# A change to a kernel

A Trainium2 kernel in Tile for eight cores. Each change is traced through the code before it is run; then its result is given, and at the end why.

## The inputs

From the reference program:

~~~python
kernel_name = 'mk_conv_preact_d2_conv_nchw64_r2_238195'
~~~

The reference program's inputs, by name, type and shape, before any split over the cores:

~~~text
x: bfloat16 [4, 32, 128, 128]
L0_conv_W_in: bfloat16 [255, 32]
L0_conv_W_dw: bfloat16 [85, 1, 3, 3]
L0_conv_fft_weight: bfloat16 [85, 1, 1, 8, 5]
L0_conv_W_out: bfloat16 [32, 85]
L1_conv_W_in: bfloat16 [255, 32]
L1_conv_W_dw: bfloat16 [85, 1, 3, 3]
L1_conv_fft_weight: bfloat16 [85, 1, 1, 8, 5]
L1_conv_W_out: bfloat16 [32, 85]
~~~

## The kernel

This version passes the check below.

~~~python
import numpy as np
import ml_dtypes
import concourse.bass as bass
import concourse.tile as tile
from contextlib import ExitStack
from concourse import mybir
from concourse.libnrt import get_dma_mask_from_physical, logical_to_physical_core_id, PhysicalAddress
BF = mybir.dt.bfloat16
F32 = mybir.dt.float32
U32 = mybir.dt.uint32
AF = mybir.ActivationFunctionType
ALU = mybir.AluOpType
HID, DIM = 85, 32
GN_EPS = 1e-5
def input_shard_spec():
    return {"x": (("core_a", "core_b"), None, "hbm", None)}
def _dft():
    rows, widx = [], []
    hh, ww = np.meshgrid(np.arange(8), np.arange(8), indexing="ij")
    for v in range(5):
        for u in range(8):
            if v in (0, 4):
                if u > 4:
                    continue
                ids = [(u, v)] if u in (0, 4) else [(u, v), (8 - u, v)]
            else:
                ids = [(u, v)]
            ph = 2 * np.pi * (u * hh + v * ww) / 8
            c, s = np.cos(ph), np.sin(ph)
            for b in ((c,) if (v in (0, 4) and u in (0, 4)) else (c, s)):
                rows.append((b / np.linalg.norm(b)).reshape(64))
                widx.append(ids)
    F = np.array(rows)
    assert F.shape == (64, 64) and np.allclose(F @ F.T, np.eye(64))
    S = np.zeros((40, 64))
    for f, ids in enumerate(widx):
        for (u, v) in ids:
            S[u * 5 + v, f] += 1.0 / len(ids)
    return F, S
def _consts():
    F, S = _dft()
    A = np.zeros((8, 2, 8, 2, 64))
    for p in range(2):
        A[:, p, :, p, :] = F.reshape(64, 8, 8).transpose(1, 2, 0)
    A = A.reshape(128, 128)
    cb = np.zeros((128, 512))
    cb[:, 0:128] = np.eye(128)
    cb[:, 128:256] = A
    cb[:, 256:384] = A.T
    cb[0:40, 384:448] = S
    cb[0:40, 448:512] = S
    k = np.arange(128)
    cf = (k[:, None] % 32 == k[None, :] % 32).astype(np.float32) / 16384.0
    return cb.astype(ml_dtypes.bfloat16), cf
def _peer(arm, r):
    me = arm.logical
    phys = logical_to_physical_core_id(me - me % 8 + r, arm.node_id_4)
    pa = PhysicalAddress.from_phys(phys, node_id=arm.node_id_4)
    return dict(pid=pa.pnc, routing_id=pa.rid, dma_engine_mask=get_dma_mask_from_physical(arm.pa.phys, phys))
def _engines(mask):
    return bin(mask).count("1")
def kernel(tc, ins, outs):
    nc = tc.nc
    cb_np, cf_np = _consts()
    cb_d = nc.inline_tensor(cb_np, name="cb")
    cf_d = nc.inline_tensor(cf_np, name="cf")
    x, out = ins["x"], outs[0]
    ET = mybir.EngineType
    GROUPS = [list(range(8))]
    with ExitStack() as es:
        pool = es.enter_context(tc.sbuf_pool(name="c", bufs=1))
        work = es.enter_context(tc.sbuf_pool(name="w", bufs=4))
        psA = es.enter_context(tc.psum_pool(name="pa", bufs=4))
        psB = es.enter_context(tc.psum_pool(name="pb", bufs=4))
        dram = es.enter_context(tc.tile_pool(name="d", bufs=1, space=bass.MemoryType.DRAM))
        es.enter_context(tc.manual_schedule(engines={ET.PE, ET.Activation, ET.DVE}))
        XB0 = pool.tile([128, 2, 1024], BF, name="XB0")
        XP = [pool.tile([128, 18, 130], BF, name=f"XP{l}") for l in range(2)]
        XS = [pool.tile([128, 2, 2, 512], BF, name=f"XS{l}") for l in range(2)]
        XH = [pool.tile([128, 2, 2, 4, 128], BF, name=f"XH{l}") for l in range(2)]
        HX = [pool.tile([128, 128], BF, name=f"HX{l}") for l in range(2)]
        st = [pool.tile([128, 2, n], F32, name=f"st{n}") for n in (2, 4)]
        sx = [pool.tile([128, 2, n], F32, name=f"sx{n}") for n in (2, 4)]
        X2 = pool.tile([128, 4, 512], BF, name="X2")
        obuf = [dram.tile([4, DIM, 2, 4, 512], BF, name=f"obuf{q}") for q in range(4)]
        cb = pool.tile([128, 512], BF, name="cbs")
        comb = pool.tile([128, 128], F32, name="cfs")
        msk = pool.tile([128, 2], F32, name="msks")
        mhalf = pool.tile([128, 1], F32, name="mhalf")
        for kr in range(2):
            nc.sync.dma_start(out=XB0[:, kr, :], in_=x[0, :, :, :].rearrange("c (j k r) w -> k j c (r w)", j=4, k=2)[kr])
        nc.scalar.dma_start(out=cb[:], in_=cb_d[:])
        def load(l, q):
            W_in, W_dw, W_ff, W_out = (ins[f"L{l}_conv_{n}"] for n in ("W_in", "W_dw", "fft_weight", "W_out"))
            win = pool.tile([HID, 3, DIM], BF, name=f"win{l}")
            q.dma_start(out=win[:], in_=W_in[:, :].rearrange("(t o) c -> o t c", t=3))
            wdw = pool.tile([HID, 9], BF, name=f"wdw{l}")
            q.dma_start(out=wdw[:], in_=W_dw[:, :, :, :].rearrange("o u a b -> o (u a b)"))
            wff = pool.tile([HID, 40], BF, name=f"wff{l}")
            q.dma_start(out=wff[:], in_=W_ff[:, :, :, :, :].rearrange("o u t a b -> o (u t a b)"))
            wou = pool.tile([DIM, HID], BF, name=f"wou{l}")
            q.dma_start(out=wou[:], in_=W_out[:, :])
            return win, wdw, wff, wou
        raw0 = load(0, nc.scalar)
        nc.sync.dma_start(out=comb[:], in_=cf_d[:])
        rows_j = x[0, :, :, :].rearrange("c (j r) w -> r j c w", j=4)
        nc.sync.dma_start(out=XP[0][32:128, 0, 1:129], in_=rows_j[15, 0:3])
        nc.sync.dma_start(out=XP[0][0:96, 17, 1:129], in_=rows_j[0, 1:4])
        raw1 = load(1, nc.sync)
        for l in range(2):
            nc.gpsimd.memset(HX[l][:].bitcast(U32), 0)
        nc.gpsimd.memset(mhalf[:], -0.5)
        I, A, AT, E = cb[:, 0:128], cb[:, 128:256], cb[:, 256:384], cb[0:40, 384:512]
        def bank(p=None):
            return psB.tile([128, 512], F32, name="b")
        def expand(l, raw):
            win, wdw, _, _ = raw
            rep = pool.tile([HID, 3, 4, DIM], BF, name=f"rep{l}")
            nc.gpsimd.tensor_copy(out=rep[:], in_=win[:].unsqueeze(2).broadcast_to([HID, 3, 4, DIM]))
            dia = pool.tile([HID, 9, HID], BF, name=f"dia{l}")
            nc.gpsimd.tensor_tensor(out=dia[:], in0=I[0:HID, 0:HID].unsqueeze(1).broadcast_to([HID, 9, HID]),
                                    in1=wdw[:].unsqueeze(2).broadcast_to([HID, 9, HID]), op=ALU.mult)
            return rep, dia
        def weights(l, raw, exp):
            _, _, wff, wou = raw
            rep, dia = exp
            lt = [rep[:, t].rearrange("o g c -> o (g c)") for t in range(3)]
            r = {}
            pt = bank()
            for t in range(2):
                nc.tensor.matmul(pt[:, HID * t:HID * t + HID], lt[1 + t], I[0:HID, 0:HID], start=True, stop=True)
            nc.tensor.matmul(pt[0:HID, 200:200 + DIM], wou[:], I[0:DIM, 0:DIM], start=True, stop=True)
            nc.tensor.matmul(pt[0:40, 240:240 + HID], wff[:], I[0:HID, 0:HID], start=True, stop=True)
            r["wfg"] = pool.tile([128, 2, HID], F32, name=f"wfg{l}")
            nc.scalar.activation(out=r["wfg"][:], in_=pt[:, 0:2 * HID].rearrange("p (t o) -> p t o", t=2), func=AF.Copy)
            wft = pool.tile([40, HID], BF, name=f"wft{l}")
            nc.vector.tensor_copy(out=wft[:], in_=pt[0:40, 240:240 + HID])
            r["wo"] = pool.tile([HID, DIM], BF, name=f"wo{l}")
            nc.vector.tensor_copy(out=r["wo"][:], in_=pt[0:HID, 200:200 + DIM])
            r["wc"] = pool.tile([128, 9, HID], F32, name=f"wc{l}")
            for t0, n in ((0, 6), (6, 3)):
                pt = bank()
                nc.tensor.matmul(pt[:, 0:n * HID], lt[0], dia[:, t0:t0 + n].rearrange("o t k -> o (t k)"), start=True, stop=True)
                nc.scalar.activation(out=r["wc"][:, t0:t0 + n], in_=pt[:, 0:n * HID].rearrange("p (t o) -> p t o", o=HID), func=AF.Copy)
            pt = bank()
            nc.tensor.matmul(pt[:, 0:HID], E, wft[:], start=True, stop=True)
            r["wr"] = pool.tile([128, HID], F32, name=f"wr{l}")
            nc.vector.tensor_copy(out=r["wr"][:], in_=pt[:, 0:HID])
            r["dc"] = pool.tile([HID, 1], F32, name=f"dc{l}")
            nc.vector.tensor_copy(out=r["dc"][:], in_=wff[:, 0:1])
            return r
        def exchange(l, edges):
            n = 2 + 2 * l
            with tc.collective(replica_groups=GROUPS, shared_outs=[sx[l][:], HX[l][:]], sems=2, stream=f"pair{l}") as cc:
                for arm in tc.SwitchCoreId([ET.Pool]):
                    rank = arm.logical % 8
                    t = _peer(arm, rank ^ 1)
                    e = _engines(t["dma_engine_mask"])
                    if l == 0:
                        nc.gpsimd.memset(msk[:, 0:1], float(rank % 2))
                        nc.gpsimd.memset(msk[:, 1:2], float(1 - rank % 2))
                    for src, dst in edges(rank % 2):
                        cc.remote_dma(dst, src, remote_sem=cc.sems[0], **t)
                    cc.remote_dma(sx[l][:], st[l][:], remote_sem=cc.sems[1], **t)
                    cc.wait_inc(cc.sems[1], e, acquire=[sx[l][:]])
                    cc.wait_inc(cc.sems[0], len(edges(rank % 2)) * e, acquire=[HX[l][:]])
        def affine(l, w):
            n = 2 + 2 * l
            ps = bank()
            nc.tensor.matmul(ps[:, 0:2 * n], comb[:], st[l][:].rearrange("p a n -> p (a n)"), start=True, stop=False)
            nc.tensor.matmul(ps[:, 0:2 * n], comb[:], sx[l][:].rearrange("p a n -> p (a n)"), start=False, stop=True)
            m = pool.tile([128, 2], F32, name=f"mm{l}")
            nc.vector.tensor_reduce(out=m[:], in_=ps[:, 0:2 * n].rearrange("p (a n) -> p a n", a=2), axis=mybir.AxisListType.X, op=ALU.add)
            v = pool.tile([128, 2], F32, name=f"vv{l}")
            nc.vector.scalar_tensor_tensor(out=v[:, 0:1], in0=m[:, 0:1], scalar=m[:, 0:1], in1=m[:, 1:2], op0=ALU.mult, op1=ALU.subtract, reverse1=True)
            nc.vector.tensor_scalar(out=v[:, 1:2], in0=v[:, 0:1], scalar1=0.0, scalar2=GN_EPS, op0=ALU.max, op1=ALU.add)
            s = pool.tile([128, 1], F32, name=f"sc{l}")
            nc.gpsimd.tensor_tensor(out=s[:], in0=v[:, 1:2], in1=mhalf[:], op=ALU.pow)
            mhl = pool.tile([128, 2], BF, name=f"mhl{l}")
            nc.vector.tensor_scalar(out=mhl[:, 0:1], in0=m[:, 0:1], scalar1=-1.0, scalar2=None, op0=ALU.mult)
            nc.vector.scalar_tensor_tensor(out=mhl[:, 1:2], in0=m[:, 0:1], scalar=-1.0, in1=mhl[:, 0:1], op0=ALU.mult, op1=ALU.subtract)
            wg = pool.tile([128, HID], BF, name=f"wge{l}")
            nc.scalar.activation(out=wg[:], in_=w["wfg"][:, 1], func=AF.Copy, scale=s[:])
            wf = pool.tile([128, HID], BF, name=f"wfe{l}")
            nc.vector.tensor_scalar(out=wf[:], in0=w["wfg"][:, 0], scalar1=s[:], scalar2=None, op0=ALU.mult)
            wc = pool.tile([128, 9, HID], BF, name=f"wce{l}")
            nc.scalar.activation(out=wc[:, 0:4], in_=w["wc"][:, 0:4], func=AF.Copy, scale=s[:])
            nc.vector.tensor_scalar(out=wc[:, 4:9], in0=w["wc"][:, 4:9], scalar1=s[:], scalar2=None, op0=ALU.mult)
            mp = pool.tile([128, 2], F32, name=f"mp{l}")
            nc.gpsimd.tensor_tensor(out=mp[:], in0=m[:, 0:1].broadcast_to([128, 2]), in1=msk[:], op=ALU.mult)
            for i, p0, row in ((0, 0, 0), (1, 96, 17)):
                nc.gpsimd.tensor_scalar(out=XP[l][p0:p0 + 32, row, 1:129], in0=HX[l][p0:p0 + 32, :],
                                        scalar1=msk[p0:p0 + 32, i:i + 1], scalar2=mp[p0:p0 + 32, 1 - i:2 - i], op0=ALU.mult, op1=ALU.add)
            nc.gpsimd.tensor_copy(out=XP[l][:, :, 0:130:129], in_=m[:, 0:1].unsqueeze(1).broadcast_to([128, 18, 2]))
            return dict(w, wfe=wf, wge=wg, wce=wc, mhl=mhl, m=m)
        def gate_bias(l, w):
            pb = psA.tile([128, 512], F32, name="cv")
            for i in range(2):
                nc.tensor.matmul(pb[0:HID, 0:1], w["wge"][0:32, :], w["mhl"][0:32, i:i + 1], start=(i == 0), stop=(i == 1), tile_position=(0, 0))
            w["bg"] = pool.tile([HID, 1], F32, name=f"bg{l}")
            nc.vector.tensor_copy(out=w["bg"][:], in_=pb[0:HID, 0:1])
        def conv_bias(l, w):
            pb = psA.tile([128, 512], F32, name="cv")
            for i in range(2):
                nc.tensor.matmul(pb[0:HID, 0:1], w["wfe"][0:32, :], w["mhl"][0:32, i:i + 1], start=(i == 0), stop=(i == 1), tile_position=(0, 0))
            for t in range(9):
                for i in range(2):
                    nc.tensor.matmul(pb[0:HID, 1:2], w["wce"][0:32, t, :], w["mhl"][0:32, i:i + 1],
                                     start=(t == 0 and i == 0), stop=(t == 8 and i == 1), tile_position=(0, 0))
            w["bc"] = pool.tile([HID, 1], F32, name=f"bc{l}")
            pc = pool.tile([HID, 2], F32, name=f"pc{l}")
            nc.vector.tensor_copy(out=pc[:], in_=pb[0:HID, 0:2])
            nc.vector.scalar_tensor_tensor(out=w["bc"][:], in0=pc[:, 0:1], scalar=w["dc"][:], in1=pc[:, 1:2], op0=ALU.mult, op1=ALU.add)
        def transform(l, kr, hh):
            p0 = bank()
            for s in range(4):
                nc.tensor.matmul(p0[:, 128 * s:128 * s + 128], XS[l][:, kr, hh, 128 * s:128 * s + 128], I, start=True, stop=True)
            xt = work.tile([128, 4, 128], BF, name="xt")
            nc.scalar.activation(out=xt[:].rearrange("p s n -> p (s n)"), in_=p0[:], func=AF.Copy)
            p1 = bank()
            for s in range(4):
                nc.tensor.matmul(p1[:, 128 * s:128 * s + 128], xt[:, s, :], A, start=True, stop=True)
            nc.scalar.activation(out=XH[l][:, kr, hh].rearrange("p s n -> p (s n)"), in_=p1[:], func=AF.Copy)
        def mix(l, w, kr, hh):
            pts = [bank() for _ in range(4)]
            for s in range(4):
                for j in range(4):
                    nc.tensor.matmul(pts[j][:, HID * s:HID * s + HID], XH[l][32 * j:32 * j + 32, kr, hh, s, :], w["wfe"][32 * j:32 * j + 32, :],
                                     start=True, stop=True, tile_position=(32 * j, 0))
            v2 = work.tile([128, 4, 4, HID], BF, name="v2")
            for j in range(4):
                nc.vector.tensor_tensor(out=v2[:, j], in0=pts[j][:, 0:4 * HID].rearrange("p (s o) -> p s o", s=4),
                                        in1=w["wr"][:].unsqueeze(1).broadcast_to([128, 4, HID]), op=ALU.mult)
            return v2
        def gate(l, w, g, ge, pair):
            a, b = g
            pts = {j: bank() for j in pair}
            for j in pair:
                P = slice(32 * j, 32 * j + 32)
                rhs = XS[0][P, a, b, :] if l == 0 else XP[1][P, 1 + 8 * a + 4 * b:5 + 8 * a + 4 * b, 1:129]
                o = pts[j][0:HID, :] if l == 0 else pts[j][0:HID, :].rearrange("p (r w) -> p r w", w=128)
                nc.tensor.matmul(o, w["wge"][P, :], rhs, start=True, stop=True, tile_position=(32 * j, 0))
            for j in pair:
                nc.scalar.activation(out=ge[:, j, :], in_=pts[j][0:HID, :], func=AF.Gelu, bias=w["bg"][:])
        def conv(l, w, g, cvs, taps):
            a, b = g
            for t in taps:
                dy, dx = t // 3, t % 3
                for j in range(4):
                    P = slice(32 * j, 32 * j + 32)
                    if l == 0:
                        rhs = XP[0][P, 8 * a + dy:8 * a + dy + 8, 64 * b + dx:64 * b + dx + 64].rearrange("p r (s w) -> p s r w", w=16)
                        o = cvs[j][0:HID, :].rearrange("p (s r w) -> p s r w", s=4, w=16)
                    else:
                        rhs = XP[1][P, 8 * a + 4 * b + dy:8 * a + 4 * b + dy + 4, dx:dx + 128]
                        o = cvs[j][0:HID, :].rearrange("p (r w) -> p r w", w=128)
                    nc.tensor.matmul(o, w["wce"][P, t, :], rhs, start=(t == 0), stop=False, tile_position=(32 * j, 0))
        def inverse(l, w, g, cvs, v2s, ge):
            a, b = g
            fu = work.tile([HID, 4, 512], BF, name="fu")
            for j in range(4):
                if l == 0:
                    for s in range(4):
                        nc.tensor.matmul(cvs[j][0:HID, 128 * s:128 * s + 128], v2s[0][:, j, s, :], AT, start=False, stop=(s == 3))
                else:
                    o = cvs[j][0:HID, :].rearrange("p (r s w) -> p s r w", s=8, w=16)
                    for s in range(8):
                        nc.tensor.matmul(o[:, s], v2s[s // 4][:, j, s % 4, :], AT[:, 64 * b:64 * b + 64], start=False, stop=(s == 7))
                if j % 2 == 0:
                    nc.vector.scalar_tensor_tensor(out=fu[:, j, :], in0=cvs[j][0:HID, :], scalar=w["bc"][:], in1=ge[:, j, :], op0=ALU.add, op1=ALU.mult)
                else:
                    tm = work.tile([HID, 512], BF, name="tm")
                    nc.scalar.activation(out=tm[:], in_=cvs[j][0:HID, :], func=AF.Identity, bias=w["bc"][:])
                    nc.vector.tensor_tensor(out=fu[:, j, :], in0=tm[:], in1=ge[:, j, :], op=ALU.mult)
            return fu
        def wout(l, w, q, g, fu):
            a, b = g
            po = bank()
            for j in range(4):
                nc.tensor.matmul(po[32 * j:32 * j + 32, :], w["wo"][:], fu[:, j, :], start=True, stop=True, tile_position=(0, 32 * j))
            if l == 0:
                nc.vector.scalar_tensor_tensor(out=XS[1][:, a, b, :], in0=po[:], scalar=1.0, in1=XS[0][:, a, b, :], op0=ALU.mult, op1=ALU.add,
                                               accum_out=st[1][:, 0, q:q + 1])
                jk = work.tile([128, 512], BF, name="jk")
                nc.scalar.activation(out=jk[:], in_=XS[1][:, a, b, :], func=AF.Square, accum_out=st[1][:, 1, q:q + 1])
                strips = XS[1][:, a, b, :].rearrange("p (s r w) -> p r s w", s=4, w=16)
                nc.gpsimd.tensor_copy(out=XP[1][:, 1 + 8 * a:9 + 8 * a, 1 + 64 * b:65 + 64 * b].rearrange("p r (s w) -> p r s w", w=16), in_=strips)
                if a == 0:
                    nc.sync.dma_start(out=XP[1][0:96, 17, 1 + 64 * b:65 + 64 * b], in_=strips[32:128, 0])
                else:
                    nc.sync.dma_start(out=XP[1][32:128, 0, 1 + 64 * b:65 + 64 * b], in_=strips[0:96, 7])
            else:
                nc.vector.tensor_tensor(out=X2[:, q, :].rearrange("p (r w) -> p r w", w=128), in0=po[:].rearrange("p (r w) -> p r w", w=128),
                                        in1=XP[1][:, 1 + 8 * a + 4 * b:5 + 8 * a + 4 * b, 1:129], op=ALU.add)
                nc.sync.dma_start(out=out[0, :, 0:64, :].rearrange("c (j q r) w -> q j c (r w)", j=4, q=4)[q], in_=X2[:, q, :])
        G = ((0, 0), (0, 1), (1, 0), (1, 1))
        def layer(l, w, fill, tail):
            new = lambda n: work.tile([HID, 4, 512], BF, name=n)
            ge = new("ge")
            gate(l, w, G[0], ge, (0, 1))
            gate_bias_done = None
            v2 = {}
            v2[0] = mix(l, w, *G[0])
            gate(l, w, G[0], ge, (2, 3))
            if l == 1:
                v2[1] = mix(l, w, *G[1])
            conv_bias(l, w)
            prev = None
            for q, g in enumerate(G):
                nxt = q + 1 < 4
                k = q + 1 + l
                if k < 4:
                    v2[k] = mix(l, w, *G[k])
                cvs = [psA.tile([128, 512], F32, name="cv") for _ in range(4)]
                conv(l, w, g, cvs, range(0, 4))
                if nxt:
                    gn = new("ge")
                    gate(l, w, G[q + 1], gn, (0, 1))
                conv(l, w, g, cvs, range(4, 7))
                if nxt:
                    gate(l, w, G[q + 1], gn, (2, 3))
                conv(l, w, g, cvs, range(7, 9))
                fu = inverse(l, w, g, cvs, [v2[q]] if l == 0 else [v2[2 * g[0]], v2[2 * g[0] + 1]], ge)
                if prev is not None:
                    wout(l, w, q - 1, G[q - 1], prev)
                for f in fill[q]:
                    f()
                prev = fu
                if nxt:
                    ge = gn
            wout(l, w, 3, G[3], prev)
            for f in tail:
                f()
        exp0 = expand(0, raw0)
        for kr in range(2):
            jk = work.tile([128, 1024], BF, name="jq")
            nc.scalar.activation(out=jk[:], in_=XB0[:, kr, :], func=AF.Square, accum_out=st[0][:, 1, kr:kr + 1])
            nc.vector.tensor_copy(out=XS[0][:, kr].rearrange("p h (s r w) -> p r (h s) w", s=4, w=16),
                                  in_=XB0[:, kr, :].rearrange("p (r s w) -> p r s w", s=8, w=16))
            jk = work.tile([128, 1024], BF, name="jr")
            nc.vector.tensor_scalar(out=jk[:], in0=XB0[:, kr, :], scalar1=1.0, scalar2=0.0, op0=ALU.mult, op1=ALU.add, accum_out=st[0][:, 0, kr:kr + 1])
            nc.gpsimd.tensor_copy(out=XP[0][:, 1 + 8 * kr:9 + 8 * kr, 1:129], in_=XB0[:, kr, :].rearrange("p (r w) -> p r w", w=128))
        exchange(0, lambda odd: [(XB0[0:32, 0, 0:128], HX[0][96:128, :])] if odd else [(XB0[96:128, 1, 896:1024], HX[0][0:32, :])])
        w0 = weights(0, raw0, exp0)
        transform(0, 0, 0)
        transform(0, 0, 1)
        w0 = affine(0, w0)
        exp1 = expand(1, raw1)
        gate_bias(0, w0)
        box = {}
        def prep1():
            box["w"] = weights(1, raw1, exp1)
        T = lambda l, g: (lambda: transform(l, *g))
        layer(0, w0, [[T(0, G[2])], [T(0, G[3])], [prep1, T(1, G[0])], [T(1, G[1])]], [])
        def edges1(odd):
            return [(XP[1][0:32, 1, 1:129], HX[1][96:128, :])] if odd else [(XP[1][96:128, 16, 1:129], HX[1][0:32, :])]
        exchange(1, edges1)
        transform(1, *G[2])
        w1 = affine(1, box["w"])
        gate_bias(1, w1)
        transform(1, *G[3])
        layer(1, w1, [[]] * 4, [])
        with tc.collective(replica_groups=GROUPS, shared_outs=[o[:] for o in obuf], sems=4, stream="gather") as cc:
            for arm in tc.SwitchCoreId([ET.Pool]):
                rank = arm.logical % 8
                if rank:
                    t = _peer(arm, 0)
                    for q in range(4):
                        cc.remote_dma(obuf[q][rank // 2, :, rank % 2].rearrange("c j n -> j c n"), X2[:, q, :], remote_sem=cc.sems[q], **t)
                else:
                    cc.wait_entry_barrier(synchronizes=[o[:] for o in obuf])
                    tot = 0
                    for r in range(1, 8):
                        src = logical_to_physical_core_id(arm.logical + r, arm.node_id_4)
                        tot += _engines(get_dma_mask_from_physical(src, arm.pa.phys))
                    for q in range(4):
                        cc.wait_inc(cc.sems[q], tot, acquire=[obuf[q][:]])
                        dst = out[:, :, :, :].rearrange("b c (f j q r) w -> q (b c) (f j) (r w)", f=2, j=4, q=4)[q]
                        src = obuf[q][:].rearrange("b c f j n -> (b c) (f j) n")
                        nc.gpsimd.dma_start(out=dst[32:128], in_=src[32:128])
                        nc.gpsimd.dma_start(out=dst[0:32, 4:8], in_=src[0:32, 4:8])
~~~

## The check

Each version is built for the chip and then run in the instruction-level simulator with its race detector on. The run must end, and the outputs must be finite and agree with the reference within bounds. A version can fail by a data race, a semaphore race, a deadlock, NaN or inf, wrong values, a read of memory that it has not written, or a refusal by the build. The simulator fills memory that was never written with NaN and refuses most reads of bytes that still belong to an earlier tile. Tile gives a tile its slot at its first write; tiles of one tag take their slots in the order in which the code first writes them, while other ready work may be reordered; a deadlock over slots is found when the kernel is built. The race detector takes semaphore waits and drains, with what follows from them, as order. Queue order serves between TensorE's matmuls and transposes, except in the row-tile case below; on another engine it does not order a compute instruction's write after an earlier compute instruction's read, whatever the distance. It also counts as data races, when nothing orders them, two engines on one PSUM bank and 32-partition quadrant, reads included; two matmuls from different row tiles of one tiling mode into one bank and quadrant; and two Pool instructions in which different Q7 cores both read or both write the same 16 partitions, the cores being counted from each operand's start partition. A wait on an engine's compute instruction covers its earlier compute instructions. Most reads of SBUF or PSUM bytes last written under another tensor's name are refused, padding included.

## Change 1, to the kernel above

~~~diff
--- before.py
+++ after.py
@@ -73,7 +73,7 @@
         psA = es.enter_context(tc.psum_pool(name="pa", bufs=4))
         psB = es.enter_context(tc.psum_pool(name="pb", bufs=4))
         dram = es.enter_context(tc.tile_pool(name="d", bufs=1, space=bass.MemoryType.DRAM))
-        es.enter_context(tc.manual_schedule(engines={ET.PE, ET.Activation, ET.DVE}))
+        es.enter_context(tc.manual_schedule(engines={ET.PE, ET.Activation, ET.DVE, ET.Pool}))
         XB0 = pool.tile([128, 2, 1024], BF, name="XB0")
         XP = [pool.tile([128, 18, 130], BF, name=f"XP{l}") for l in range(2)]
         XS = [pool.tile([128, 2, 2, 512], BF, name=f"XS{l}") for l in range(2)]
@@ -102,6 +102,9 @@
             q.dma_start(out=wou[:], in_=W_out[:, :])
             return win, wdw, wff, wou
         raw0 = load(0, nc.scalar)
+        one = pool.tile([128, 1], F32, name="one")
+        nc.vector.memset(one[:], 0.0)
+        nc.scalar.activation(out=one[:], in_=one[:], func=AF.Gelu)
         nc.sync.dma_start(out=comb[:], in_=cf_d[:])
         rows_j = x[0, :, :, :].rearrange("c (j r) w -> r j c w", j=4)
         nc.sync.dma_start(out=XP[0][32:128, 0, 1:129], in_=rows_j[15, 0:3])
@@ -111,8 +114,8 @@
             nc.gpsimd.memset(HX[l][:].bitcast(U32), 0)
         nc.gpsimd.memset(mhalf[:], -0.5)
         I, A, AT, E = cb[:, 0:128], cb[:, 128:256], cb[:, 256:384], cb[0:40, 384:512]
-        def bank(p=None):
-            return psB.tile([128, 512], F32, name="b")
+        def bank(a=False):
+            return psA.tile([128, 512], F32, name="cv") if a else psB.tile([128, 512], F32, name="b")
         def expand(l, raw):
             win, wdw, _, _ = raw
             rep = pool.tile([HID, 3, 4, DIM], BF, name=f"rep{l}")
@@ -121,34 +124,40 @@
             nc.gpsimd.tensor_tensor(out=dia[:], in0=I[0:HID, 0:HID].unsqueeze(1).broadcast_to([HID, 9, HID]),
                                     in1=wdw[:].unsqueeze(2).broadcast_to([HID, 9, HID]), op=ALU.mult)
             return rep, dia
-        def weights(l, raw, exp):
+        def weights_a(l, raw, exp):
             _, _, wff, wou = raw
             rep, dia = exp
             lt = [rep[:, t].rearrange("o g c -> o (g c)") for t in range(3)]
             r = {}
-            pt = bank()
+            pt = bank(l == 0)
             for t in range(2):
                 nc.tensor.matmul(pt[:, HID * t:HID * t + HID], lt[1 + t], I[0:HID, 0:HID], start=True, stop=True)
             nc.tensor.matmul(pt[0:HID, 200:200 + DIM], wou[:], I[0:DIM, 0:DIM], start=True, stop=True)
             nc.tensor.matmul(pt[0:40, 240:240 + HID], wff[:], I[0:HID, 0:HID], start=True, stop=True)
-            r["wfg"] = pool.tile([128, 2, HID], F32, name=f"wfg{l}")
-            nc.scalar.activation(out=r["wfg"][:], in_=pt[:, 0:2 * HID].rearrange("p (t o) -> p t o", t=2), func=AF.Copy)
             wft = pool.tile([40, HID], BF, name=f"wft{l}")
             nc.vector.tensor_copy(out=wft[:], in_=pt[0:40, 240:240 + HID])
             r["wo"] = pool.tile([HID, DIM], BF, name=f"wo{l}")
             nc.vector.tensor_copy(out=r["wo"][:], in_=pt[0:HID, 200:200 + DIM])
-            r["wc"] = pool.tile([128, 9, HID], F32, name=f"wc{l}")
-            for t0, n in ((0, 6), (6, 3)):
-                pt = bank()
-                nc.tensor.matmul(pt[:, 0:n * HID], lt[0], dia[:, t0:t0 + n].rearrange("o t k -> o (t k)"), start=True, stop=True)
-                nc.scalar.activation(out=r["wc"][:, t0:t0 + n], in_=pt[:, 0:n * HID].rearrange("p (t o) -> p t o", o=HID), func=AF.Copy)
-            pt = bank()
+            r["wfg"] = pool.tile([128, 2, HID], F32, name=f"wfg{l}")
+            nc.scalar.activation(out=r["wfg"][:], in_=pt[:, 0:2 * HID].rearrange("p (t o) -> p t o", t=2), func=AF.Copy)
+            pt = bank(l == 0)
             nc.tensor.matmul(pt[:, 0:HID], E, wft[:], start=True, stop=True)
             r["wr"] = pool.tile([128, HID], F32, name=f"wr{l}")
             nc.vector.tensor_copy(out=r["wr"][:], in_=pt[:, 0:HID])
             r["dc"] = pool.tile([HID, 1], F32, name=f"dc{l}")
             nc.vector.tensor_copy(out=r["dc"][:], in_=wff[:, 0:1])
             return r
+        def weights_b(l, exp, r):
+            rep, dia = exp
+            r["wc"] = pool.tile([128, 9, HID], F32, name=f"wc{l}")
+            for t0, n in ((0, 6), (6, 3)):
+                pt = bank(l == 0)
+                nc.tensor.matmul(pt[:, 0:n * HID], rep[:, 0].rearrange("o g c -> o (g c)"), dia[:, t0:t0 + n].rearrange("o t k -> o (t k)"),
+                                 start=True, stop=True)
+                if t0 == 0:
+                    nc.scalar.activation(out=r["wc"][:, t0:t0 + n], in_=pt[:, 0:n * HID].rearrange("p (t o) -> p t o", o=HID), func=AF.Copy)
+                else:
+                    nc.vector.tensor_copy(out=r["wc"][:, t0:t0 + n], in_=pt[:, 0:n * HID].rearrange("p (t o) -> p t o", o=HID))
         def exchange(l, edges):
             n = 2 + 2 * l
             with tc.collective(replica_groups=GROUPS, shared_outs=[sx[l][:], HX[l][:]], sems=2, stream=f"pair{l}") as cc:
@@ -164,10 +173,13 @@
                     cc.remote_dma(sx[l][:], st[l][:], remote_sem=cc.sems[1], **t)
                     cc.wait_inc(cc.sems[1], e, acquire=[sx[l][:]])
                     cc.wait_inc(cc.sems[0], len(edges(rank % 2)) * e, acquire=[HX[l][:]])
-        def affine(l, w):
+        def own_stats(l):
             n = 2 + 2 * l
             ps = bank()
             nc.tensor.matmul(ps[:, 0:2 * n], comb[:], st[l][:].rearrange("p a n -> p (a n)"), start=True, stop=False)
+            return ps
+        def affine(l, w, ps):
+            n = 2 + 2 * l
             nc.tensor.matmul(ps[:, 0:2 * n], comb[:], sx[l][:].rearrange("p a n -> p (a n)"), start=False, stop=True)
             m = pool.tile([128, 2], F32, name=f"mm{l}")
             nc.vector.tensor_reduce(out=m[:], in_=ps[:, 0:2 * n].rearrange("p (a n) -> p a n", a=2), axis=mybir.AxisListType.X, op=ALU.add)
@@ -194,44 +206,50 @@
             nc.gpsimd.tensor_copy(out=XP[l][:, :, 0:130:129], in_=m[:, 0:1].unsqueeze(1).broadcast_to([128, 18, 2]))
             return dict(w, wfe=wf, wge=wg, wce=wc, mhl=mhl, m=m)
         def gate_bias(l, w):
-            pb = psA.tile([128, 512], F32, name="cv")
+            pb = bank()
             for i in range(2):
                 nc.tensor.matmul(pb[0:HID, 0:1], w["wge"][0:32, :], w["mhl"][0:32, i:i + 1], start=(i == 0), stop=(i == 1), tile_position=(0, 0))
             w["bg"] = pool.tile([HID, 1], F32, name=f"bg{l}")
             nc.vector.tensor_copy(out=w["bg"][:], in_=pb[0:HID, 0:1])
         def conv_bias(l, w):
-            pb = psA.tile([128, 512], F32, name="cv")
-            for i in range(2):
-                nc.tensor.matmul(pb[0:HID, 0:1], w["wfe"][0:32, :], w["mhl"][0:32, i:i + 1], start=(i == 0), stop=(i == 1), tile_position=(0, 0))
+            pb = bank()
+            nc.tensor.matmul(pb[0:HID, 0:2], w["wfe"][0:32, :], w["mhl"][0:32, :], start=True, stop=True, tile_position=(0, 0))
             for t in range(9):
-                for i in range(2):
-                    nc.tensor.matmul(pb[0:HID, 1:2], w["wce"][0:32, t, :], w["mhl"][0:32, i:i + 1],
-                                     start=(t == 0 and i == 0), stop=(t == 8 and i == 1), tile_position=(0, 0))
+                nc.tensor.matmul(pb[0:HID, 2:4], w["wce"][0:32, t, :], w["mhl"][0:32, :], start=(t == 0), stop=(t == 8), tile_position=(0, 0))
+            pc = pool.tile([HID, 2], F32, name=f"pc{l}")
+            nc.vector.tensor_reduce(out=pc[:], in_=pb[0:HID, 0:4].rearrange("p (a b) -> p a b", b=2), axis=mybir.AxisListType.X, op=ALU.add)
             w["bc"] = pool.tile([HID, 1], F32, name=f"bc{l}")
-            pc = pool.tile([HID, 2], F32, name=f"pc{l}")
-            nc.vector.tensor_copy(out=pc[:], in_=pb[0:HID, 0:2])
             nc.vector.scalar_tensor_tensor(out=w["bc"][:], in0=pc[:, 0:1], scalar=w["dc"][:], in1=pc[:, 1:2], op0=ALU.mult, op1=ALU.add)
-        def transform(l, kr, hh):
-            p0 = bank()
+        def evac(o, i, dve):
+            if dve:
+                nc.vector.tensor_copy(out=o, in_=i)
+            else:
+                nc.scalar.activation(out=o, in_=i, func=AF.Copy)
+        xts = {}
+        def trans_a(l, g, dve=False, a=False):
+            kr, hh = g
+            p0 = bank(a)
             for s in range(4):
                 nc.tensor.matmul(p0[:, 128 * s:128 * s + 128], XS[l][:, kr, hh, 128 * s:128 * s + 128], I, start=True, stop=True)
-            xt = work.tile([128, 4, 128], BF, name="xt")
-            nc.scalar.activation(out=xt[:].rearrange("p s n -> p (s n)"), in_=p0[:], func=AF.Copy)
-            p1 = bank()
+            xt = xts[l, g] = work.tile([128, 4, 128], BF, name="xt")
+            evac(xt[:].rearrange("p s n -> p (s n)"), p0[:], dve)
+        def trans_b(l, g, dve=False, a=False):
+            kr, hh = g
+            xt = xts[l, g]
+            p1 = bank(a)
             for s in range(4):
                 nc.tensor.matmul(p1[:, 128 * s:128 * s + 128], xt[:, s, :], A, start=True, stop=True)
-            nc.scalar.activation(out=XH[l][:, kr, hh].rearrange("p s n -> p (s n)"), in_=p1[:], func=AF.Copy)
-        def mix(l, w, kr, hh):
-            pts = [bank() for _ in range(4)]
+            evac(XH[l][:, kr, hh].rearrange("p s n -> p (s n)"), p1[:], dve)
+        def mix(l, w, g, v2, pair):
+            kr, hh = g
+            pts = {j: bank() for j in pair}
             for s in range(4):
-                for j in range(4):
+                for j in pair:
                     nc.tensor.matmul(pts[j][:, HID * s:HID * s + HID], XH[l][32 * j:32 * j + 32, kr, hh, s, :], w["wfe"][32 * j:32 * j + 32, :],
                                      start=True, stop=True, tile_position=(32 * j, 0))
-            v2 = work.tile([128, 4, 4, HID], BF, name="v2")
-            for j in range(4):
+            for j in pair:
                 nc.vector.tensor_tensor(out=v2[:, j], in0=pts[j][:, 0:4 * HID].rearrange("p (s o) -> p s o", s=4),
                                         in1=w["wr"][:].unsqueeze(1).broadcast_to([128, 4, HID]), op=ALU.mult)
-            return v2
         def gate(l, w, g, ge, pair):
             a, b = g
             pts = {j: bank() for j in pair}
@@ -266,7 +284,7 @@
                     o = cvs[j][0:HID, :].rearrange("p (r s w) -> p s r w", s=8, w=16)
                     for s in range(8):
                         nc.tensor.matmul(o[:, s], v2s[s // 4][:, j, s % 4, :], AT[:, 64 * b:64 * b + 64], start=False, stop=(s == 7))
-                if j % 2 == 0:
+                if j not in ((1,) if l == 0 else (1, 3)):
                     nc.vector.scalar_tensor_tensor(out=fu[:, j, :], in0=cvs[j][0:HID, :], scalar=w["bc"][:], in1=ge[:, j, :], op0=ALU.add, op1=ALU.mult)
                 else:
                     tm = work.tile([HID, 512], BF, name="tm")
@@ -292,45 +310,47 @@
             else:
                 nc.vector.tensor_tensor(out=X2[:, q, :].rearrange("p (r w) -> p r w", w=128), in0=po[:].rearrange("p (r w) -> p r w", w=128),
                                         in1=XP[1][:, 1 + 8 * a + 4 * b:5 + 8 * a + 4 * b, 1:129], op=ALU.add)
-                nc.sync.dma_start(out=out[0, :, 0:64, :].rearrange("c (j q r) w -> q j c (r w)", j=4, q=4)[q], in_=X2[:, q, :])
         G = ((0, 0), (0, 1), (1, 0), (1, 1))
-        def layer(l, w, fill, tail):
-            new = lambda n: work.tile([HID, 4, 512], BF, name=n)
-            ge = new("ge")
-            gate(l, w, G[0], ge, (0, 1))
-            gate_bias_done = None
-            v2 = {}
-            v2[0] = mix(l, w, *G[0])
-            gate(l, w, G[0], ge, (2, 3))
-            if l == 1:
-                v2[1] = mix(l, w, *G[1])
-            conv_bias(l, w)
+        def layer(l, w, before, after):
+            new = lambda: work.tile([HID, 4, 512], BF, name="ge")
+            ge = [new() for _ in range(1)]
+            v2 = [work.tile([128, 4, 4, HID], BF, name="v2")]
+            gate(l, w, G[0], ge[0], (0, 1))
+            mix(l, w, G[0], v2[0], (0, 1))
+            jobs = [lambda: gate(l, w, G[0], ge[0], (2, 3)), lambda: mix(l, w, G[0], v2[0], (2, 3)), lambda: conv_bias(l, w)]
+            todo = list(range(1, 4))
             prev = None
             for q, g in enumerate(G):
-                nxt = q + 1 < 4
-                k = q + 1 + l
-                if k < 4:
-                    v2[k] = mix(l, w, *G[k])
+                if q + 1 < 4:
+                    ge.append(new())
+                    jobs += [lambda p=p, f=f: f(p) for p in ((0, 1), (2, 3)) for f in
+                             ((lambda p: gate(l, w, G[q + 1], ge[q + 1], p)),)]
+                for k in ([1, 2] if q == 0 else [q + 2]) if l == 1 else [q + 1]:
+                    if k < 4:
+                        v2.append(work.tile([128, 4, 4, HID], BF, name="v2"))
+                        new_jobs = [lambda k=k, p=p: mix(l, w, G[k], v2[k], p) for p in ((0, 1), (2, 3))]
+                        gates = [] if q + 1 >= 4 else jobs[-2:]
+                        if len(gates) == 2 and k == q + 1:
+                            jobs = jobs[:-2] + [gates[0], new_jobs[0], gates[1], new_jobs[1]]
+                        elif len(gates) == 2 and l == 1 and q > 0:
+                            jobs = jobs[:-2] + [gates[0], new_jobs[0], gates[1], new_jobs[1]]
+                        else:
+                            jobs += new_jobs
                 cvs = [psA.tile([128, 512], F32, name="cv") for _ in range(4)]
-                conv(l, w, g, cvs, range(0, 4))
-                if nxt:
-                    gn = new("ge")
-                    gate(l, w, G[q + 1], gn, (0, 1))
-                conv(l, w, g, cvs, range(4, 7))
-                if nxt:
-                    gate(l, w, G[q + 1], gn, (2, 3))
-                conv(l, w, g, cvs, range(7, 9))
-                fu = inverse(l, w, g, cvs, [v2[q]] if l == 0 else [v2[2 * g[0]], v2[2 * g[0] + 1]], ge)
+                n = len(jobs)
+                for t in range(9):
+                    while jobs and (n - len(jobs)) * 8 <= t * n:
+                        jobs.pop(0)()
+                    conv(l, w, g, cvs, [t])
+                for f in before[q]:
+                    f()
+                fu = inverse(l, w, g, cvs, [v2[q]] if l == 0 else [v2[2 * g[0]], v2[2 * g[0] + 1]], ge[q])
                 if prev is not None:
                     wout(l, w, q - 1, G[q - 1], prev)
-                for f in fill[q]:
+                for f in after[q]:
                     f()
                 prev = fu
-                if nxt:
-                    ge = gn
             wout(l, w, 3, G[3], prev)
-            for f in tail:
-                f()
         exp0 = expand(0, raw0)
         for kr in range(2):
             jk = work.tile([128, 1024], BF, name="jq")
@@ -339,27 +359,35 @@
                                   in_=XB0[:, kr, :].rearrange("p (r s w) -> p r s w", s=8, w=16))
             jk = work.tile([128, 1024], BF, name="jr")
             nc.vector.tensor_scalar(out=jk[:], in0=XB0[:, kr, :], scalar1=1.0, scalar2=0.0, op0=ALU.mult, op1=ALU.add, accum_out=st[0][:, 0, kr:kr + 1])
-            nc.gpsimd.tensor_copy(out=XP[0][:, 1 + 8 * kr:9 + 8 * kr, 1:129], in_=XB0[:, kr, :].rearrange("p (r w) -> p r w", w=128))
         exchange(0, lambda odd: [(XB0[0:32, 0, 0:128], HX[0][96:128, :])] if odd else [(XB0[96:128, 1, 896:1024], HX[0][0:32, :])])
-        w0 = weights(0, raw0, exp0)
-        transform(0, 0, 0)
-        transform(0, 0, 1)
-        w0 = affine(0, w0)
+        trans_a(0, G[0], False, True)
+        trans_a(0, G[1], True, True)
+        w0 = weights_a(0, raw0, exp0)
+        trans_b(0, G[0], False, False)
+        trans_b(0, G[1], True, False)
+        ps0 = own_stats(0)
+        weights_b(0, exp0, w0)
+        for kr in range(2):
+            nc.vector.tensor_copy(out=XP[0][:, 1 + 8 * kr:9 + 8 * kr, 1:129], in_=XB0[:, kr, :].rearrange("p (r w) -> p r w", w=128))
+        w0 = affine(0, w0, ps0)
         exp1 = expand(1, raw1)
         gate_bias(0, w0)
+        TA = lambda l, g: (lambda: trans_a(l, G[g]))
+        TB = lambda l, g: (lambda: trans_b(l, G[g]))
         box = {}
-        def prep1():
-            box["w"] = weights(1, raw1, exp1)
-        T = lambda l, g: (lambda: transform(l, *g))
-        layer(0, w0, [[T(0, G[2])], [T(0, G[3])], [prep1, T(1, G[0])], [T(1, G[1])]], [])
-        def edges1(odd):
-            return [(XP[1][0:32, 1, 1:129], HX[1][96:128, :])] if odd else [(XP[1][96:128, 16, 1:129], HX[1][0:32, :])]
-        exchange(1, edges1)
-        transform(1, *G[2])
-        w1 = affine(1, box["w"])
+        def prep_a():
+            box["w"] = weights_a(1, raw1, exp1)
+        def prep_b():
+            weights_b(1, exp1, box["w"])
+        trans_a(0, G[2])
+        layer(0, w0, [[TB(0, 2), TA(0, 3)], [TB(0, 3), TA(1, 0)], [prep_b, TB(1, 0), TA(1, 1)], [TB(1, 1), TA(1, 2)]],
+              [[], [prep_a], [], [TB(1, 2)]])
+        exchange(1, lambda odd: [(XP[1][0:32, 1, 1:129], HX[1][96:128, :])] if odd else [(XP[1][96:128, 16, 1:129], HX[1][0:32, :])])
+        trans_a(1, G[3])
+        ps1 = own_stats(1)
+        w1 = affine(1, box["w"], ps1)
         gate_bias(1, w1)
-        transform(1, *G[3])
-        layer(1, w1, [[]] * 4, [])
+        layer(1, w1, [[TB(1, 3)], [], [], []], [[]] * 4)
         with tc.collective(replica_groups=GROUPS, shared_outs=[o[:] for o in obuf], sems=4, stream="gather") as cc:
             for arm in tc.SwitchCoreId([ET.Pool]):
                 rank = arm.logical % 8
@@ -374,6 +402,7 @@
                         src = logical_to_physical_core_id(arm.logical + r, arm.node_id_4)
                         tot += _engines(get_dma_mask_from_physical(src, arm.pa.phys))
                     for q in range(4):
+                        nc.gpsimd.dma_start(out=out[0, :, 0:64, :].rearrange("c (j q r) w -> q j c (r w)", j=4, q=4)[q], in_=X2[:, q, :])
                         cc.wait_inc(cc.sems[q], tot, acquire=[obuf[q][:]])
                         dst = out[:, :, :, :].rearrange("b c (f j q r) w -> q (b c) (f j) (r w)", f=2, j=4, q=4)[q]
                         src = obuf[q][:].rearrange("b c f j n -> (b c) (f j) n")
~~~

### Trace

1. The diff in order.
- `manual_schedule` gains `ET.Pool`.
- `one`, a [128,1] tile, gets a DVE memset and an in-place Gelu.
- `bank(a)` chooses psA tag `cv` or psB tag `b`.
- `weights` becomes `weights_a` and `weights_b`; the second `wc` evacuation moves to DVE.
- `own_stats` takes over the first matmul of `affine`, holding `ps` in psB.
- `gate_bias` and `conv_bias` move to psB; `conv_bias` writes columns 0:2 and 2:4 and reduces them.
- `transform` splits into `trans_a` (reads XS, writes `xt`) and `trans_b` (reads `xt`, writes XH).
- `mix` works on pairs of j and writes into a passed `v2`.
- `inverse` changes which j go through ScalarE.
- `wout` loses the out DMA for layer 1; rank 0 now issues it on Pool.
- `layer` takes `before` and `after` lists and a job queue.
- XP[0] interior copies move from Pool to DVE; the top-level order changes.

2. `one`: are its bytes written before the Gelu reads them? `nc.vector.memset(one[:], 0.0)` precedes it under the same name, and Gelu(0) is 0. The memset covers all 128 rows, so the question closes.

3. psA before layer 0 takes six `cv` tiles: two from `trans_a`, two from `weights_a`, two from `weights_b`, on 4 slots. The fifth, the first of `weights_b`, needs the first `trans_a` bank, whose reader is the ScalarE copy into `xt`. That copy stands earlier in ScalarE order and waits on nothing later. The sixth needs the DVE copy of the second `trans_a`, also earlier. No cycle arises there.

4. psB: `ps0 = own_stats(0)` holds one bank until the `tensor_reduce` in `affine`. Between them `weights_b(0)` uses psA, so no psB request is stuck behind it. For l=1 `own_stats(1)` is followed directly by `affine`. Matmul 1 has `start=True`, matmul 2 `start=False`, same columns 0:2n, and no other group uses the bank.

5. `conv_bias`: does the `start=True` on columns 2:4 harm columns 0:2? The Trainium skill's PSUM page says that `first_mm` clears the written-bits of the bank in the written quadrants, not the data. The group on 0:2 is one complete matmul, so its data stay. The nine taps accumulate on 2:4. The reduce of `p (a b)` with b=2 gives pc[:,0] = sum of columns 0 and 1, pc[:,1] = sum of 2 and 3, as the former pairs of matmuls gave. It closes.

6. The job queue, layer 1, q=0. The list starts with three jobs; two gates join; k=1 interleaves as gate(01), mix1(01), gate(23), mix1(23); k=2 appends two mixes. n=9. At t=0 the test `(n - len(jobs)) * 8 <= t * n` is 0<=0, one pop; then 8<=0 fails. At t=4, pops go on while 8p<=36, to five in all. At t=8, 8p<=72 lets the ninth job out. All jobs run within their own trip, so the late-bound `q` in the gate lambdas still has that trip's value, and `k`, `p` are bound by default. At q=3 the list is empty and the loop only runs taps.

7. `mix` sources. Layer 0, trip q mixes k=q+1. XH[0] of G[1] comes from the top level; G[2] from `TB(0, 2)` in `before[0]`; G[3] from `TB(0, 3)` in `before[1]`. Each stands before trip q=1 or q=2 respectively. Layer 1, q=0 needs G[2], given by `TB(1, 2)` in `after[3]`; q=1 needs G[3], given by `TB(1, 3)` in `before[0]`. The order of these names is right.

8. `trans_a` sources. `trans_a(0, ...)` reads XS[0], which DVE writes whole in the first kr loop. For l=1 it reads `XS[l][:, kr, hh, 128 * s:128 * s + 128]`, that is XS[1]. Who writes XS[1]? Only `wout` at l=0: `out=XS[1][:, a, b, :]`. Does each write stand before its read?

9. The trip's order in `layer` is: jobs and conv, then `for f in before[q]`, then `fu = inverse(...)`, then `if prev is not None: wout(l, w, q - 1, G[q - 1], prev)`, then `after[q]`. By hand for layer 0:
- q=0: `before[0]` = TB(0,2), TA(0,3). `prev` is None, so no `wout`. `prev = fu`.
- q=1: `before[1]` = TB(0,3), TA(1,0). TA(1,0) reads XS[1][:,0,0,:]. Only afterwards does `wout(0, w, 0, G[0], prev)` write that quarter.
- q=2: `before[2]` = prep_b, TB(1,0), TA(1,1). TA(1,1) reads XS[1][:,0,1,:], written by `wout` 1 later in the same trip.
- q=3: TA(1,2) reads XS[1][:,1,0,:], written by `wout` 2 later in the same trip.

10. Could some other line fill XS[1] first, or could the scheduler move the read behind the write? No memset or DMA names XS[1]; the initial copies name XS[0]. PE and DVE are under `manual_schedule`, and dependencies follow the order in which code is traced: the matmul precedes the write, so the write becomes the one that must come after the read. In the old code `T(1, G[0])` sat in `fill[2]`, which ran after `wout` 1, and `T(1, G[1])` in `fill[3]`, after `wout` 2. The new position is ahead of the matching `wout`. At TA(1,0) the tile has had no write at all, so it has no slot given by a write and no contents. The suspicion holds on every core and every schedule.

11. The rest, briefly. XP[0] interiors on DVE are in SBUF and come before `affine`. `prep_a` in `after[1]` precedes `prep_b` in `before[2]`, so `box["w"]` exists. `exp1` is set before. In rank 0 the local DMA writes `out[0, :, 0:64]`, that is b=0, f=0, which the gather's `dst[32:128]` and `dst[0:32, 4:8]` leave out; the X2 reads follow the `wout` writes.

12. Weighing: the slot, bank and job questions close. The certain fault is the read in TA(1,0), in the second trip of layer 0, of XS[1] bytes that nobody has written; TA(1,1) and TA(1,2) repeat it on other quarters. Were the bytes let through, they would be NaN and spread through XH[1], but the unwritten read itself is met first. The forecast is a read of never-written memory.

Verdict before the run: it reads memory that it has not written, or goes out of bounds (chance of passing: 3 in 100).

### Result

The version read memory that it had not written, or went out of bounds.

~~~text
concourse.bass_interp.WorkerFailure: Worker process crashed during simulation: 1 (exit code 1), 2 (exit code 1), 3 (exit code 1), 4 (exit code 1), 5 (exit code 1), 6 (exit code 1), 7 (exit code 1), 8 (exit code 1)
Worker 1 raised RuntimeError: Attempt to read data for sbuf tensor XS1_114 (id: 10) accessed memory that's uninitialized
(The other workers' errors are in this exception's `raised`, and on stderr.)
~~~

## Trying a fix

Step 9 already found it: the uninitialized read of `XS1_114` is `TA(1,0)` in `before[1]`, ahead of `wout` 0. `TA(1,1)` and `TA(1,2)` slip likewise. Each needs its place after that trip's `wout`, hence in `after`; moving `before` itself would displace the layer 0 jobs too.

~~~diff
--- before.py
+++ after.py
@@ -381,6 +381,6 @@
             weights_b(1, exp1, box["w"])
         trans_a(0, G[2])
-        layer(0, w0, [[TB(0, 2), TA(0, 3)], [TB(0, 3), TA(1, 0)], [prep_b, TB(1, 0), TA(1, 1)], [TB(1, 1), TA(1, 2)]],
-              [[], [prep_a], [], [TB(1, 2)]])
+        layer(0, w0, [[TB(0, 2), TA(0, 3)], [TB(0, 3)], [prep_b, TB(1, 0)], [TB(1, 1)]],
+              [[], [prep_a, TA(1, 0)], [TA(1, 1)], [TA(1, 2), TB(1, 2)]])
         exchange(1, lambda odd: [(XP[1][0:32, 1, 1:129], HX[1][96:128, :])] if odd else [(XP[1][96:128, 16, 1:129], HX[1][0:32, :])])
         trans_a(1, G[3])
~~~

Each layer 1 `trans_a` now follows the `wout` that writes its quarter, and every `trans_b` still follows its `trans_a`. The `xt` tag keeps its order on four slots, and each psB bank is evacuated by an earlier ScalarE copy, so no slot cycle appears. The remaining risk is a fault that the early crash hid, in the Pool order, the collectives or the moved output DMA; none shows by reading. Chance of passing: 83 in 100.

The patched version passed the check.

The run confirms that with the three `trans_a` calls moved the kernel passes on all eight cores; the patched version was not run on a chip. The patch cures the fault and adds no order beyond the reads' need, save that `TA(1, 0)` now also stands behind `prep_a`. It gives up the stage between `TA(1, 2)` and `TB(1, 2)`, which now stand side by side in `after[3]`. `TA(1, 0)` and `TA(1, 1)` could also stand in `before[2]` and `before[3]`, each ahead of its `trans_b`, so `after` is not the only place for them. The sentence on the psB banks before the run is too wide: ScalarE copies empty the banks of the moved `trans_a` calls, but DVE reads out those of `mix`, `conv_bias` and `wout`.

## Why change 1 failed

The rule comes from the check: most reads of bytes never written are refused, this matmul's among them. Before the change, layer 1's transforms of G[0] and G[1] stood in `fill[2]` and `fill[3]`, run after `wout` 1 and `wout` 2, and those of G[2] and G[3] came after the whole of layer 0.

A chip would be harmed too (not run): the transform takes old SBUF bytes into XH[1] and layer 1, and nothing recomputes it after `wout`.

The trace in hindsight. The forecast was right, and steps 8 to 10 decided it. The result settles step 12's ranking: the build went through and the simulator stopped at the unwritten read before any NaN was reported. That `TA(1, 0)` is the very access rests on order, since the message names no instruction. Step 10 says too much in "No memset or DMA names XS[1]": the DMAs in `wout` at l=0 read it through `strips`. None writes it, so the step's conclusion stands. The patched version keeps the job queue and the slots and banks that steps 3 to 6 judged, so its pass agrees with those steps.

To carry over. When a software-pipelined loop moves a stage from a list run after the previous trip's output to one run before it, write out each trip in order and check that everything the stage reads has already been written by an earlier call.
